# A change to a kernel

A Trainium2 kernel in raw Bass. Each change is traced through the code before it is run; then its result is given, and at the end why.

## The inputs

From the reference program:

~~~python
kernel_name = 'mk_adaln_d2_jaxref_r8_20d611'
~~~

The reference program's inputs, by name, type and shape:

~~~text
L0_attn_x: float32 [8, 256, 256]
L0_attn_Wq: float32 [256, 256]
L0_attn_Wk: float32 [256, 64]
L0_attn_Wv: float32 [256, 64]
L0_attn_Wo: float32 [256, 256]
L0_ffn_W1: float32 [1024, 256]
L0_ffn_W2: float32 [256, 1024]
L0_ffn_W3: float32 [1024, 256]
L0_c: float32 [8, 256]
L0_wmod: float32 [256, 1536]
L1_attn_Wq: float32 [256, 2048]
L1_attn_bq: float32 [2048]
L1_attn_Wk: float32 [256, 128]
L1_attn_bk: float32 [128]
L1_attn_Wv: float32 [256, 128]
L1_attn_bv: float32 [128]
L1_attn_Wo: float32 [2048, 256]
L1_attn_bo: float32 [256]
L1_ffn_gate_w: float32 [16, 256]
L1_ffn_w13: float32 [16, 352, 256]
L1_ffn_w2: float32 [16, 256, 176]
L1_ffn_sw13: float32 [704, 256]
L1_ffn_sw2: float32 [256, 352]
L1_c: float32 [8, 256]
L1_wmod: float32 [256, 1536]
~~~

## The kernel

This version passes the check below. Parts that the changes do not touch are left out, as marked.

~~~python
from contextlib import ExitStack
import concourse.bass as bass
from concourse import mybir
import numpy as np
F32 = mybir.dt.float32
F32R = mybir.dt.float32r
BF16 = mybir.dt.bfloat16
I32 = mybir.dt.int32
ALU = mybir.AluOpType
ACT = mybir.ActivationFunctionType
AX = mybir.AxisListType
P = 128
NB = 8
T = 256
D = 256
KC = D // P
TT = T // P
KV = 8
REP = 4
DH = 8
HID = 1024
HT = HID // P
EXP = 16
TOPK = 6
INNER = 176
SHARED = 2 * INNER
HALVES = 2 * EXP
SHH = 4
CHAIN_AT = 4
LATE_AT = 10
PROBS_AT = 8192
WIDE = 2 * INNER
WCOLS = WIDE + D
HK = INNER // 2
REGION = NB * T
NTOK = NB * T
PAIRS = NTOK * TOPK
NT = PAIRS // P + EXP
NSH = NB * TT * 2
NTT = NB * TT
SUMS = 3
C_IDX, C_W = D, D + 1
ROW = 288
XROWS = EXP * REGION + P
AROWS = NTOK + P
HEADS1 = 16
SC0 = DH ** -0.5
SC1 = 1.0 / 128
EPS = 1e-5
MASK = -1e38
# ... lines 51 to 57 stand in the diff
C_ID, C_HAD, C_MASK, C_COS, C_SIN = 0, P, 2 * P, 3 * P, 3 * P + T
C_ONES = C_SIN + T
C_ALL = C_ONES + 1
S_Q = C_ALL
S_K = S_Q + REP * 2 * P
S_ALL = S_K + 2 * 2 * P
def shape_constants():
    c = np.zeros((P, S_ALL), np.float32)
    c[:, C_ID:C_ID + P] = np.eye(P)
    had = np.ones((1, 1), np.float32)
    while had.shape[0] < P:
        had = np.block([[had, had], [had, -had]])
    c[:, C_HAD:C_HAD + P] = had
    t = np.arange(P)
    c[:, C_MASK:C_MASK + P] = np.where(t[None, :] > t[:, None], MASK, 0.0)
    theta = (1.0 / np.float32(10000.0) ** (np.arange(0, DH, 2, dtype=np.float32) / DH)).astype(np.float32)
    freqs = np.outer(np.arange(T, dtype=np.float32), theta).astype(np.float32)
    d = np.arange(P) % DH
    c[:, C_COS:C_COS + T] = np.cos(freqs).T[d % (DH // 2)]
    c[:, C_SIN:C_SIN + T] = np.sin(freqs).T[d % (DH // 2)] * np.where(d < DH // 2, -1.0, 1.0)[:, None]
    for g in range(4):
        for d in range(DH):
            for r in range(REP):
                row = 32 * g + DH * r + d
                q = S_Q + r * 2 * P + 32 * g + d
                c[row, q] = c[row, q + DH] = 1.0
                c[row, q + P + 2 * DH] = 1.0
            for h in range(2):
                row = 32 * h + DH * g + d
                k = S_K + h * 2 * P + 32 * g + d
                c[row, k] = c[row, k + 2 * DH] = 1.0
                c[row, k + P + DH] = 1.0
        c[32 * g + 3 * DH:32 * g + 3 * DH + 2, C_ONES] = 1.0
# ... lines 91 to 104 stand in the diff
    pad = np.zeros((P, ROW), np.float32)
    pad[:, C_IDX] = NTOK + t
    return b, f, pad
def spread(ap, axis, n):
    shape = list(ap.shape)
    shape[axis] = n
    return ap.to_broadcast(shape)
def wait(eng, sem, b, per, n):
    v = b * per + n
    if v > 0:
        eng.wait_ge(sem, v)
class Order:
    def __init__(self, sem):
        self.sem, self.n = sem, 0
    def __call__(self, eng, ins):
        self.n += 1
        ins.then_inc(self.sem, 1)
        eng.wait_ge(self.sem, self.n)
def a_bank(u):
    return 4 if u < NTT else u % 2
def g_bank(q):
    return 2 if q % 2 == 0 else 5
def h_bank(q):
    return 6 if q < NSH or q % 2 else 3
def y_bank(u):
    return 7 if u < NTT or u % 2 else 4
def tile_of(q):
    return q // 2 if q < NSH else q - NSH + NTT
def same_bank(q, bank):
    p = q - 1
    while p >= 0 and bank(p) != bank(q):
        p -= 1
    return p
def adaln_two_layers(nc, x, consts, routeb, routef, padrows, cT, wmod, wq, wk, wv, wo, w13, w2, wk1, wv1, bcol1, wo1,
                     bo1, gate, moe, gate_rows, hs, xs, acc, out):
    ctx = ExitStack()
    with ctx:
        def sb(name, shape, dt=F32):
            return ctx.enter_context(nc.sbuf_tensor(name, shape, dt))
# ... lines 144 to 153 left out
        WV1 = sb("wv1", [P, KC, P])
        BC1 = sb("bias_kv1", [P, 2])
        WO1 = sb("wo1_summed", [P, D])
        BO1 = sb("bo1", [P, D])
        GW = sb("gate_w", [P, KC, EXP])
        CT = sb("cond_T", [P, 2, KC, NB])
        CS = sb("cond_silu", [P, 2, KC, NB])
        MODC = sb("mod_cols", [P, 2, NB, 8])
        GB_ = [sb("gate_b_attn", [P, D]), sb("gate_b_ffn", [P, D])]
        LMX = sb("r_max", [P, TT])
        SE = sb("r_exp", [P, TT, EXP])
        ZZ = sb("r_sum", [P, TT])
        RZ = sb("r_rsum", [P, TT])
        S18 = sb("r_scores", [P, TT, EXP + 2])
        M8 = sb("r_top8", [P, TT, 8])
        RP = sb("r_replaced", [P, TT, EXP + 2])
        CW = sb("r_combine", [P, TT, EXP])
        WS = sb("r_wsum", [P, TT])
        SEL = sb("r_selected", [P, TT, EXP], BF16)
        PO = sb("r_place", [P, TT, EXP])
        MP = sb("r_places", [P, TT, 8])
        CNT = sb("r_counts", [P, NB + 1, EXP], BF16)
        SC = sb("r_selected_both", [P, EXP], BF16)
        IDB = sb("ident_bf16", [P, P], BF16)
        HALF = sb("minus_half", [P, TT])
        ST, MV, VE, RS = ([[sb(f"{n}{l}{w}", [P] + shape) for w in "af"] for l in range(2)] for n, shape in (
            ("bn", [TT, 6]), ("mv", [TT, 2]), ("ve", [TT]), ("rstd", [TT])))
        with nc.sbuf_tensor("tile_onehot", [P, NT, EXP], BF16) as OH, nc.sbuf_tensor("tile_y", [P, 4, D], F32) as YS, \
                nc.sbuf_tensor("tile_index", [P, NT], I32) as IX:
            OHT = YS[:, :, :].rearrange("p a d -> p (a d)").bitcast(BF16)[:, 0:NT * EXP].rearrange(
                "p (i e) -> p i e", e=EXP)
        XN = [sb("xn_attn", [P, TT, D]), sb("xn_ffn", [P, TT, D])]
        HTT = [sb("hT_attn", [P, KC, T]), sb("hT_ffn", [P, KC, T])]
        HFH = sb("hT_ffn_high", [P, KC, T], F32R)
        HFL = sb("hT_ffn_low", [P, KC, T], F32R)
# ... lines 189 to 195 stand in the diff
        TE = sb("tile_ends", [P, 4, EXP])
        TS = sb("tile_sums", [P, 4])
        def slot(j, per):
            def of(j):
                return 1 if j % 3 == 0 and j == per - 1 else j % 3
            before = j - 1
            while of(before % per) != of(j):
                before -= 1
            return of(j), before
        ACCR = aliased("acc_rows", [P, NB, SUMS, TT * D])
        WALL = aliased("moe_weights", [P, HALVES, 2, WCOLS], F32R)
        RAWS = [(0, SHH), (SHH, LATE_AT), (10, 14), (14, 18), (18, 22), (22, 26), (26, 30), (30, 32)]
        with ExitStack() as over:
            RAW = [over.enter_context(nc.sbuf_tensor(f"moe_raw{lo}", [P, hi - lo, 2, WCOLS], F32)) for lo, hi in RAWS]
        def raw_half(n):
            i = max(i for i, (lo, _) in enumerate(RAWS) if lo <= n)
            return RAW[i][:, n - RAWS[i][0], 1, :]
        WE = WALL[:, :, :, :].rearrange("p (e k) h c -> p e (k h c)", k=2)
        with ExitStack() as over:
            over.enter_context(nc.sbuf_tensor("chain_start", [P, CHAIN_AT * 2 * WCOLS], F32))
            def s1(name, shape, dt=F32):
                return over.enter_context(nc.sbuf_tensor(name, shape, dt))
            XN2 = s1("xn_1", [P, TT, D])
            HT2 = s1("hT_1", [P, KC, T])
            L1B = s1("attn1", [P, 3, T])
            HR = s1("token_rows", [P, 2, TT, ROW])
            GB2 = s1("gate_b_1", [P, D])
            SM = s1("softmax1", [P, 8])
        KT1, VT1, OT1 = L1B[:, 0, :], L1B[:, 1, :], L1B[:, 0, :]
        V1 = L1B[:, 2, :].rearrange("p (i d) -> p i d", i=TT)
        NM1, NMB1, DEN1, RDN1 = SM[:, 0:2], SM[:, 2:4], SM[:, 4:6], SM[:, 6:8]
        layer0 = ExitStack()
        SETUP = layer0.enter_context(nc.sbuf_tensor("setup_area", [P, 10 * 2 * WCOLS], F32))
        WMOD = SETUP[:, 0:6144].rearrange("p (l k n) -> p l k n", l=2, k=KC)
        WO1RAW = SETUP[:, 0:4096].rearrange("p (h d) -> p h d", h=HEADS1)
# ... lines 231 to 273 left out
        WKEEP = sb("moe_all", [P, HALVES, 2, WCOLS], F32R)
        XT = sb("tile_rows", [P, 4, ROW])
        YB = [sb(f"shared_y{i}", [P, D]) for i in range(2)]
        RFL = sb("route_tables", [P, F_ALL - F_ROW])
        CMP = YS[:, 0, :].rearrange("p (e f) -> p e f", e=EXP)
        CC = RFL[:, F_LT - F_ROW:F_LT - F_ROW + NT]
# ... lines 280 to 297 left out
        RANK = B_RT[:, 2 * EXP:4 * EXP]
# ... lines 299 to 319 left out
        (cs_ready, mod_ps, mod_sb, modT_ps, modc_ready, gr_ready, w2_ps, w2_ping, w2_done, w2_split, w13_split,
         wo1_done, wo1_ps, consts_ready, late_high, early_done) = (sem(n) for n in (
            "cond_ready", "mod_in_psum", "mod_in_sbuf", "modT_in_psum", "mod_cols_ready", "gate_rows_ready",
            "w2_in_psum", "w2_evacuated", "w2_ready", "w2_split", "w13_split", "wo1_ready", "wo1_in_psum", "consts_ready",
            "late_high", "early_done"))
        late_low = sem("late_low")
# ... lines 326 to 379 left out
        NLATE = HALVES - LATE_AT
        def late_at(q):
            n = q - 6
            return LATE_AT + n if 0 <= n < NLATE else None
        LAST_AT = [-4, -3, -2, -1, 0, 1, 7, 8, 9, 10]
# ... lines 385 to 387 left out
        def _(sp):
# ... lines 389 to 405 left out
            sp.dma_start(BO1[:, :], spread(bo1.rearrange("(a d) -> a d", a=1), 0, P)).then_inc(ld_rest, 16)
            sp.dma_start(GW[:, :, :], gate).then_inc(ld_rest, 16)
            sp.dma_start(TRI1[:, :], routeb.bitcast(BF16)).then_inc(ld_route, 16)
            sp.dma_start(RF[:, :], routef[:, 0:F_ROW]).then_inc(ld_route, 16)
# ... lines 410 to 414 left out
            def gate_row(layer, side, b):
# ... lines 416 to 418 left out
                sp.dma_start(to[:, :], spread(gate_rows[layer, b:b + 1, side, :], 0, P)).then_inc(n["gate_in"], 16)
# ... lines 420 to 423 left out
            def turn0(ia, jf, nxt):
# ... lines 425 to 428 left out
                if ia == 1:
# ... lines 430 to 432 left out
                    sp.dma_start(RAW[0][:, :, 1, :], moe[:, HALVES:HALVES + SHH, :]).then_inc(ld_early, 16)
# ... lines 434 to 453 left out
            sp.dma_start(RFL[:, :], routef[:, F_ROW:F_ALL]).then_inc(ld_route, 16)
# ... lines 455 to 498 left out
            for i in range(4, NT):
                load_tile(i)
                if i % 8 == 0 and i // 8 - 3 in range(NB):
# ... lines 502 to 504 left out
                    sp.dma_start(GBALL[:, b, :], spread(gate_rows[1, b:b + 1, 1, :], 0, P)).then_inc(gates_stored, 16)
            for h in range(SUMS):
                sp.wait_ge(added[h], 16 * len(range(h, NT, SUMS)))
# ... lines 508 to 516 left out
        def _(po):
            order = Order(pool_steps)
            order(po, po.memset(HALF[:, :], -0.5))
            def norm(layer, which, b):
# ... lines 521 to 523 left out
                wait(po, m["mv"], b, 1, 1)
                wait(po, m["xn"], b, 1, 0)
                order(po, po.tensor_scalar(ve[:, :], mv[:, :, 1], EPS, None, ALU.add))
                po.tensor_tensor(rs[:, :], ve[:, :], HALF[:, :], ALU.pow).then_inc(m["rstd"], 1)
            def low_tile(j, b, per, high, low):
                i, _ = slot(j, per)
                wait(po, s[high], b, per, j + 1)
                po.tensor_tensor(HL[i][:, :], HB[i][:, :], HH[i][:, :].bitcast(F32), ALU.subtract)\
                    .then_inc(s[low], 1)
            def setup_splits():
                po.wait_ge(w2_split, 1)
                po.tensor_tensor(W2LO[:, :, :], W2F[:, :, :], W2HI[:, :, :].bitcast(F32), ALU.subtract)\
                    .then_inc(w2_split, 1)
                po.wait_ge(w13_split, 1)
                po.tensor_tensor(W13L[:, :, :, :], W13RAW[:, :, :, :], W13H[:, :, :, :].bitcast(F32), ALU.subtract)\
                    .then_inc(w13_split, 1)
            def early(n):
                po.wait_ge(ld_early, 16)
                hi = WALL[:, n, 0, :]
                po.tensor_copy(hi, raw_half(n)).then_inc(early_done, 1)
                po.wait_ge(early_done, 2 * n + 1)
                po.tensor_tensor(WALL[:, n, 1, :], raw_half(n), hi.bitcast(F32), ALU.subtract).then_inc(early_done, 1)
            def send(b, k):
                par = b % 2
                po.wait_ge(s["placed"], b + 1)
                po.wait_ge(s["row_done"], b + 1)
                po.wait_ge(s["row_set"], b + 1)
                if b == 0:
                    po.wait_ge(rows_ready, 16 * (NB + 2 * SUMS))
                for tt in range(TT):
                    po.indirect_dma_start(xs[:, :], bass.IndirectOffsetOnAxis(ap=IDX[par][:, tt, k:k + 1], axis=0),
                                          HR[:, par, tt, :], None).then_inc(sent[par], 16)
            def turn0(ia, jf, nxt):
# ... lines 557 to 571 left out
                if 2 <= ia < 2 + SHH:
                    early(ia - 2)
                tile(3)
                def causal(g, part, count):
                    pr = PR[g % 4][:, 0:4 * T].rearrange("p (r t) -> p r t", r=REP)[:, :, 0:P] if part == 0 else \
                        PR[g % 4][:, 4 * T:6 * T].rearrange("p (r t) -> p r t", r=REP)
                    wait(po, s["exp_done"], ia, 2 * KV, count)
                    po.affine_select(out=pr, in_=pr, compare_op=ALU.is_ge, fill=0.0, base=0,
                                     pattern=[[0, REP], [1, P]], channel_multiplier=-1).then_inc(s["masked"], 1)
                for g in range(KV):
                    if g % 2 == 0:
                        causal(g, 0, 2 * g + 2)
                    else:
                        causal(g - 1, 1, 2 * g + 1)
                        causal(g, 1, 2 * g + 1)
                        causal(g, 0, 2 * g + 2)
                    if g == 0 and c1 is not None:
                        norm(1, "attn", c1)
                    if g in POOL0_CTX:
                        tile(POOL0_CTX[g])
                    if g == 2 and nxt is not None:
                        norm(0, "attn", nxt)
                if c2 is not None:
                    for k in range(3):
                        send(c2, k)
                tile(7)
            norm(0, "attn", 0)
            layer0_turns(turn0)
            norm(0, "ffn", NB - 1)
            norm(1, "ffn", B5)
            norm(1, "attn", A7)
            for i in range(3 * HT):
                if i % 3 == 2:
                    low_tile(i // 3, NB - 1, HT, "high", "low")
                if i in (5, 8, 11):
                    send(B5 - 1, 3 + (i - 5) // 3)
            norm(1, "ffn", A7)
            send(B5, 0)
            norm(1, "attn", B7)
            for k in range(1, TOPK):
                send(B5, k)
            for k in range(4):
                send(B6, k)
# ... lines 615 to 622 stand in the diff
                po.wait_ge(s["y1_done"], u + 1)
                if i == 0:
                    for par in range(2):
                        po.wait_ge(sh_stored[par], 16 * NTT // 2)
                if i >= SUMS:
                    po.wait_ge(added[i % SUMS], 16 * (i // SUMS))
                po.indirect_dma_start(acc[i % SUMS][:, :], bass.IndirectOffsetOnAxis(ap=IX[:, i:i + 1], axis=0),
                                      YS[:, i % 4, :], None, compute_op=ALU.add).then_inc(added[i % SUMS], 16)
        @block.scalar
        def _(act):
            act.dma_start(xs[EXP * REGION:XROWS, :], padrows).then_inc(rows_ready, 16)
            for h in range(SUMS):
                act.dma_start(acc[h][NTOK:AROWS, :], padrows[:, 0:D]).then_inc(rows_ready, 16)
            for h in range(1, SUMS):
                act.dma_start(acc[h][0:NTOK, :].rearrange("(n p) d -> p n d", p=P),
                              spread(padrows[:, 0:D].rearrange("p (a d) -> p a d", a=1), 1, NTT)).then_inc(rows_ready, 16)
            def init_rows(b):
                n = EXP // NB * REGION
                act.dma_start(xs[b * n:(b + 1) * n, :].rearrange("(n q r) c -> n q (r c)", q=16, r=8),
                              spread(padrows.rearrange("(a q r) c -> a q (r c)", a=1, q=16), 0, n // P)).then_inc(rows_ready, 16)
            act.wait_ge(ld_x, 32)
            nc.scalar.activation(CS[:, :, :, :], CT[:, :, :, :], ACT.Tanh, scale=0.5).then_inc(act_setup, 1)
            act.wait_ge(w2_ps, 1)
            nc.scalar.activation(W2PING.rearrange("p a d -> p (a d)"), PS[:, 4:8, :].rearrange("p b n -> p (b n)"),
                                 ACT.Copy, scale=1.0 / 64).then_inc(w2_ping, 1)
            def high_weights():
                act.wait_ge(ld_selqk, 16)
                nc.scalar.activation(SELQ[:, :, :, :], SELQK[:, 0:S_K - S_Q].rearrange("p (r h n) -> p r h n", r=REP, h=2),
                                     ACT.Copy)
                nc.scalar.activation(SELK[:, :, :, :], SELQK[:, S_K - S_Q:S_ALL - S_Q].rearrange("p (c h n) -> p c h n", c=2, h=2),
                                     ACT.Copy).then_inc(act_setup, 1)
                act.wait_ge(w2_done, 1)
                nc.scalar.activation(W2HI[:, :, :], W2F[:, :, :], ACT.Copy).then_inc(w2_split, 1)
            def split_hT(layer, b):
                m = L[layer]["ffn"]
                wait(act, m["hT"], b, 1, 1)
# ... lines 659 to 824 left out
            def tile_high(q):
# ... lines 826 to 828 left out
                nc.scalar.activation(HH[q % 3][0:HK, :], BK[h_bank(q)][0:HK, 0:T], ACT.Copy,
                                     scale=0.5 if q < NSH else 1.0).then_inc(s["high"], 1)
            def tile_y(u):
                q = 2 * u + 1 if u < NTT else u - NTT + NSH
# ... lines 833 to 843 left out
            def x_high(u):
                act.wait_ge(s["xT_ps"], u + 1)
                if u >= 2:
                    used = 2 * (u - 2) + 1 if u - 2 < NTT else u - 2 - NTT + NSH
                    act.wait_ge(s["gu_ps"], G0 + used + 1)
                nc.scalar.activation(HFH[:, u % 2, :], BK[a_bank(u)][:, 0:D], ACT.Copy).then_inc(s["x_high"], 1)
            def high_half(n):
                nc.scalar.activation(WALL[:, n, 0, :], raw_half(n), ACT.Copy).then_inc(late_high, 1)
# ... lines 852 to 862 left out
            for q in range(-2, NSH + NT + 1):
                if q == -1:
                    act.wait_ge(L[0]["ffn"]["x_done"], NB)
                if q + 2 < NSH and q % 2 == 0:
                    x_high((q + 2) // 2)
                if NSH <= q + 2 < NSH + NT:
                    x_high(tile_of(q + 2))
                if 0 <= q + 1 < NSH + NT:
                    tile_tanh(q + 1)
                if 0 <= q < NSH + NT:
                    tile_high(q)
                if 0 <= q - 1 and (q - 1 >= NSH or q % 2 == 0):
# ... lines 875 to 882 left out
                if q == NSH - 10:
# ... lines 884 to 886 left out
                    act.dma_start(RAW[1][:, :, 1, :], moe[:, SHH:LATE_AT, :]).then_inc(ld_last, 16)
                if q == NSH + 1:
                    act.wait_ge(s["low"], G0 + NSH)
                    act.wait_ge(s["down_used"], G0 + NSH)
                    act.dma_start(RAW[0][:, :, 1, :], moe[:, 0:SHH, :]).then_inc(ld_last, 16)
                if q - NSH in LAST_AT:
                    n = LATE_AT - 1 - LAST_AT.index(q - NSH)
                    act.wait_ge(ld_last, 16 if n >= SHH else 32)
                    high_half(n)
        @block.vector
        def _(dve):
# ... lines 898 to 918 left out
            def norm(layer, which, b, to):
# ... lines 920 to 926 left out
                for tt in range(TT):
                    ins = dve.tensor_scalar(to[:, tt, :], xtile(b, tt), MV[layer][side][:, tt, 0:1],
                                            RS[layer][side][:, tt:tt + 1], ALU.subtract, ALU.mult)
                ins.then_inc(m["xn"], 1)
            def low_hT(layer, b):
                m = L[layer]["ffn"]
                wait(dve, m["hT_split"], b, 2, 1)
                dve.tensor_tensor(HFL[:, :, :], HTT[1][:, :, :], HFH[:, :, :].bitcast(F32), ALU.subtract)\
                    .then_inc(m["hT_split"], 1)
            def residual(b):
                m = L[0]["attn"]
                Y = XN[0][:, :, :]
                g = spread(GB_[0][:, :].rearrange("p (a d) -> p a d", a=1), 1, TT)
# ... lines 940 to 944 left out
            def ffn_residual(layer, b, Y, used, per, read, half):
                m = L[layer]["ffn"]
                if half != 1:
                    wait(dve, s[used], b, per, per)
                    wait(dve, m["gate_in"], b, 16, 16)
                    dve.tensor_tensor(Y, FO.rearrange("p (t d) -> p t d", t=TT),
                                      spread(GB_[1][:, :].rearrange("p (a d) -> p a d", a=1), 1, TT), ALU.mult)\
# ... lines 952 to 990 left out
            for h, src, dst in ((1, W2PING, W2RAW), (2, W2RAW, W2PING), (4, W2PING, W2F[:, :, :])):
# ... lines 992 to 994 left out
                ins = dve.tensor_tensor(o[:, :, 1, :], v[:, :, 0, :], v[:, :, 1, :], ALU.subtract)
# ... lines 996 to 1011 left out
            def low_qk(b, c):
                rows = P if c < 2 else 64
                wait(dve, s["qk_high"], b, 3, {2: 1, 0: 2, 1: 3}[c])
                dve.tensor_tensor(QL[0:rows, c, :], QR[0:rows, c, :], QH[0:rows, c, :].bitcast(F32),
                                  ALU.subtract).then_inc(s["qk_split"], 1)
# ... lines 1017 to 1026 left out
            def turn0(ia, jf, nxt):
# ... lines 1028 to 1042 left out
                def split_maxima(c):
# ... lines 1044 to 1047 left out
                    dve.tensor_tensor(NMS[:, :, c, 1, :, :], nm, NMS[:, :, c, 0, :, :].bitcast(F32), ALU.subtract)\
# ... lines 1049 to 1091 left out
                def contexts(n):
# ... lines 1093 to 1097 left out
                    for g in range(4):
                        ins = dve.tensor_tensor(
                            CX[:, tt, (4 * q + g) * 32:(4 * q + g + 1) * 32].rearrange("p (r d) -> p r d", r=REP),
                            v[:, g, :, 0:DH],
                            spread(rd[:, g, :].rearrange("p (r o) -> p r o", o=1), 2, DH), ALU.mult)
# ... lines 1103 to 1118 left out
                        mean(0, "attn", nxt)
                    if g == 4:
                        part("max", c1)
                    if g == 5 and nxt is not None:
                        norm(0, "attn", nxt, XN[0])
                keep(KV - 2)
                contexts(0)
                contexts(1)
                keep(KV - 1)
                contexts(2)
                contexts(3)
                part("softmax", c1)
                part("wo", c1)
                tile(7)
                if nxt is not None:
                    if prev is not None:
                        wait(dve, L[0]["ffn"]["x_done"], prev, 1, 1)
                    start0(nxt)
                part("wo_add", c1)
                residual(b)
            def gated(q):
                hid, bank = HB[q % 3][:, 0:INNER], BK[g_bank(q)]
                dve.wait_ge(s["tanh"], G0 + q + 1)
                dve.scalar_tensor_tensor(hid, hid, 1.0, bank[:, 0:INNER], ALU.add, ALU.mult).then_inc(s["act1"], 1)
                dve.wait_ge(s["act1"], q + 1)
                if q < NSH:
                    dve.tensor_tensor(hid, hid, bank[:, INNER:WIDE], ALU.mult).then_inc(s["hid"], 1)
                else:
                    i = q - NSH
                    dve.wait_ge(s["weighted"], i + 1)
                    dve.scalar_tensor_tensor(hid, hid, CC[:, i:i + 1], bank[:, INNER:WIDE], ALU.mult, ALU.mult)\
                        .then_inc(s["hid"], 1)
            def tile_low(q):
                dve.wait_ge(s["high"], G0 + q + 1)
                hi, ps = HH[q % 3][0:HK, :].bitcast(F32), BK[h_bank(q)][0:HK, 0:T]
                if q < NSH:
# ... lines 1155 to 1164 stand in the diff
                wait(dve, s["lg_ps"], b, 1, 1)
                dve.tensor_reduce(LMX[:, :], B_RT[:, 0:TT * EXP].rearrange("p (t e) -> p t e", t=TT), AX.X, ALU.max,
                                  negate=True).then_inc(s["lmax"], 1)
            def route(b, st):
                wait(dve, s["lexp"], b, TT, TT)
                st(dve, dve.reciprocal(RZ[:, :], ZZ[:, :]))
                for tt in range(TT):
                    ins = dve.tensor_scalar(S18[:, tt, 0:EXP], SE[:, tt, :], RZ[:, tt:tt + 1], None, ALU.mult)
                st(dve, ins)
                for tt in range(TT):
                    ins = dve.max(M8[:, tt, :], S18[:, tt, 0:EXP])
                st(dve, ins)
                st(dve, dve.memset(M8[:, :, TOPK:8], -1.0))
                for tt in range(TT):
                    ins = dve.match_replace(RP[:, tt, :], M8[:, tt, :], S18[:, tt, :], -2.0)
                st(dve, ins)
            def route2(b, st):
                st(dve, dve.tensor_scalar(SEL[:, :, :], RP[:, :, 0:EXP], -1.5, None, ALU.is_lt))
                st(dve, dve.tensor_tensor(SC[:, :], SEL[:, 0, :], SEL[:, 1, :], ALU.add))
                dve.tensor_tensor(CNT[:, b + 1, :], CNT[:, b, :], SC[:, :], ALU.add).then_inc(s["selected"], 1)
            def row_weights(b, st):
                st(dve, dve.tensor_tensor(CW[:, :, :], S18[:, :, 0:EXP], SEL[:, :, :], ALU.mult))
                st(dve, dve.tensor_reduce(WS[:, :], CW[:, :, :], AX.X, ALU.add))
                st(dve, dve.tensor_scalar(WS[:, :], WS[:, :], 1e-20, None, ALU.add))
                st(dve, dve.reciprocal(WS[:, :], WS[:, :]))
                if b >= 2:
                    dve.wait_ge(sent[b % 2], 16 * TT * TOPK * (b // 2))
                    dve.wait_ge(kept[b % 2], 16 * (b // 2))
                for tt in range(TT):
                    row = HR[:, b % 2, tt, :]
                    dve.tensor_copy(row[:, C_IDX:C_IDX + 1], RF[:, F_TOK + TT * b + tt:F_TOK + TT * b + tt + 1])
                    ins = dve.tensor_scalar(row[:, C_W:C_W + EXP], CW[:, tt, :], WS[:, tt:tt + 1], 0.5, ALU.mult, ALU.mult)
                ins.then_inc(s["row_set"], 1)
            def place(b, st):
                dve.wait_ge(s["rank_ps"], b + 1)
                base = spread(RF[:, F_BASE:F_BASE + EXP].rearrange("p (a e) -> p a e", a=1), 1, TT)
                st(dve, dve.tensor_tensor(PO[:, :, :], RANK.rearrange("p (t e) -> p t e", t=TT), base, ALU.add))
                st(dve, dve.tensor_tensor(PO[:, :, :], PO[:, :, :], SEL[:, :, :], ALU.mult))
                for tt in range(TT):
                    ins = dve.max(MP[:, tt, :], PO[:, tt, :])
                st(dve, ins)
                dve.tensor_scalar(IDX[b % 2][:, :, :], MP[:, :, :], -1.0, None, ALU.add).then_inc(s["placed"], 1)
            def tables(st):
                dve.wait_ge(s["rank_ps"], NB)
                dve.wait_ge(ld_route, 48)
                off = F_ROW
                step_ = RFL[:, F_STEP - off:F_STEP - off + EXP].rearrange("p (a j) -> p a j", a=1)
                lt = RFL[:, F_LT - off:F_LT - off + EXP * EXP].rearrange("p (e f) -> p e f", e=EXP)
                tiles, ends, starts, done = (TE[:, i, :] for i in range(4))
                st(dve, dve.tensor_tensor(CMP[:, :, :], spread(COUNT.rearrange("p (e a) -> p e a", a=1), 2, EXP),
                                          spread(step_, 1, EXP), ALU.is_gt))
                st(dve, dve.tensor_reduce(tiles, CMP[:, :, :], AX.X, ALU.add))
                st(dve, dve.tensor_tensor(CMP[:, :, :], spread(tiles.rearrange("p (a e) -> p a e", a=1), 1, EXP), lt, ALU.mult))
                st(dve, dve.tensor_reduce(ends, CMP[:, :, :], AX.X, ALU.add))
                st(dve, dve.tensor_tensor(starts, ends, tiles, ALU.subtract))
            def tables2(st):
                off = F_ROW
                col = RFL[:, F_COL - off:F_COL - off + 1]
                tiles, ends, starts, done = (TE[:, i, :] for i in range(4))
                st(dve, dve.tensor_scalar(done, ends, col, None, ALU.is_le))
                st(dve, dve.tensor_reduce(TS[:, 0:1], done, AX.X, ALU.add))
                st(dve, dve.tensor_tensor(done, done, tiles, ALU.mult))
                st(dve, dve.tensor_reduce(TS[:, 1:2], done, AX.X, ALU.add))
                st(dve, dve.tensor_scalar(TS[:, 2:3], TS[:, 0:1], float(REGION // P), col, ALU.mult, ALU.add))
                st(dve, dve.tensor_tensor(TS[:, 2:3], TS[:, 2:3], TS[:, 1:2], ALU.subtract))
                st(dve, dve.tensor_scalar(TAB[:, 0:1], TS[:, 2:3], float(P), float(EXP * REGION), ALU.mult, ALU.min))
# ... lines 1231 to 1238 stand in the diff
                    st(dve, dve.tensor_tensor(OHT, at, ends, ALU.is_ge))
                if n == 2:
                    dve.tensor_tensor(OH[:, :, :], OH[:, :, :], OHT, ALU.subtract).then_inc(s["onehot"], 1)
                    dve.wait_ge(s["onehot"], 1)
            def chain(what, b):
                if what == "mean":
                    mean(1, "attn", b)
                if what == "norm":
                    if b == 0:
                        dve.wait_ge(wo1_done, 1)
                        order(dve, dve.memset(S18[:, :, :], -1.0))
                        order(dve, dve.memset(CNT[:, 0, :], 0.0))
                        order(dve, dve.memset(HR[:, :, :, :], 0.0))
                        dve.wait_ge(ld_route, 32)
                    norm(1, "attn", b, x1(b))
                if what == "max":
                    wait(dve, s["s1_ps"], b, 1, 1)
                    order(dve, dve.tensor_reduce(NM1, bank1("scores", b).rearrange("p (t i) -> p t i", t=TT), AX.X, ALU.max,
                                                 negate=True))
                    dve.tensor_scalar(NMB1, NM1, SC1, None, ALU.mult).then_inc(s["nmb1"], 1)
                if what == "softmax":
                    wait(dve, s["exp1"], b, TT, TT)
                    order(dve, dve.reciprocal(RDN1, DEN1))
                if what == "wo":
                    wait(dve, s["wo1_ps"], b, 1, 1)
                    for tt in range(TT):
                        ins = dve.scalar_tensor_tensor(x1(b)[:, tt, :], bank1("wo", b)[:, tt * D:(tt + 1) * D],
                                                       RDN1[:, tt:tt + 1], BO1[:, :], ALU.mult, ALU.add)
                    ins.then_inc(s["wo1_read"], 1)
                if what == "wo_add":
                    Y, m = x1(b)[:, :, :], L[1]["attn"]
                    wait(dve, s["wo1_read"], b, 1, 1)
                    wait(dve, m["gate_in"], b, 16, 16)
                    order(dve, dve.tensor_tensor(Y, Y, spread(GB2[:, :].rearrange("p (a d) -> p a d", a=1), 1, TT), ALU.mult))
                    dve.tensor_tensor(xboth(b), xboth(b), Y, ALU.add).then_inc(m["x_done"], 1)
# ... lines 1274 to 1291 left out
                if what in ("from_start", "past_end", "onehot"):
                    onehot(order, ("from_start", "past_end", "onehot").index(what))
            start0(0)
            layer0_turns(turn0)
            mean(0, "ffn", NB - 1)
            norm(0, "ffn", NB - 1, XN[1])
            residual0(NB - 2)
            low_hT(0, NB - 1)
            for i in range(3 * HT):
                if i % 3 == 1:
                    hidden0(NB - 1, i // 3)
                for what, b in FIN_DVE.get(i, ()):
                    chain(what, b)
            def weight(i):
                u = NTT + i
                dve.wait_ge(ld_tile[u % 4], 16 * (u // 4 + 1))
                w = XT[:, u % 4, C_W:C_W + EXP]
                dve.tensor_tensor_reduce(w, w, OH[:, i, :], 1.0, 0.0, ALU.mult, ALU.add, CC[:, i:i + 1])
                dve.tensor_copy(IX[:, i:i + 1], XT[:, u % 4, C_IDX:C_IDX + 1]).then_inc(s["weighted"], 1)
            def x_low(u):
                dve.wait_ge(s["x_high"], u + 1)
                dve.tensor_tensor(HFL[:, u % 2, :], BK[a_bank(u)][:, 0:D], HFH[:, u % 2, :].bitcast(F32), ALU.subtract)\
                    .then_inc(s["x_low"], 1)
            x_low(0)
            residual0(NB - 1)
            for q in range(-2, NSH + NT):
                if -2 < q < NSH - 2 and q % 2 == 0:
                    x_low((q + 2) // 2)
                if NSH <= q + 2 < NSH + NT:
                    x_low(tile_of(q + 2))
                    weight(q + 2 - NSH)
                if 0 <= q + 1 < NSH + NT:
                    gated(q + 1)
                if 0 <= q:
                    tile_low(q)
                for what, b in SH_DVE.get(q, ()):
# ... lines 1328 to 1336 stand in the diff
                dve.wait_ge(ld_acc[b // 2], 32 * SUMS)
                for h in range(1, SUMS):
                    order(dve, dve.tensor_tensor(a0, a0, ACCR[:, b, h, :], ALU.add))
                v = a0.rearrange("p (t d) -> p t d", t=TT)
                order(dve, dve.tensor_tensor(v, v, spread(GBALL[:, b:b + 1, :], 1, TT), ALU.mult))
                dve.tensor_tensor(xboth(b), xboth(b), v, ALU.add).then_inc(s["tail_dve"], 1)
        @block.tensor
        def _(pe):
            mm = nc.tensor.matmul
            def xnT(layer, which, b, bank, src=None):
                side = 0 if which == "attn" else 1
                m = L[layer][which]
                wait(pe, m["xn"], b, 1, 1)
                for k in range(KC):
                    for tt in range(TT):
                        ins = nc.tensor.transpose(bank[:, k * T + tt * P:k * T + (tt + 1) * P],
                                                  (XN[side] if src is None else src)[:, tt, k * P:(k + 1) * P], ident)
                ins.then_inc(m["xnT"], 1)
            def product3(out, terms, low_ready=None):
                first = True
                for mi, wi in ((0, 0), (0, 1), (1, 0)):
                    if mi == 1 and low_ready is not None:
                        low_ready()
                    for n, (w, m) in enumerate(terms):
                        last = mi == 1 and n == len(terms) - 1
                        ins = mm(out, w[wi], m[mi], start=first, stop=last)
                        first = False
                return ins
            def mod_rows(l, c):
                for k in range(KC):
                    ins = mm(B_MOD[l][c][0:NB, :], CS[:, l, k, :], WMOD[:, l, k, c * 512:(c + 1) * 512],
                             start=(k == 0), stop=(k == KC - 1))
                ins.then_inc(mod_ps, 1)
            def mod_cols(l):
                pe.wait_ge(mod_sb, 3 * l + 3)
                for a in range(2):
                    for sc in range(2):
                        for k in range(KC):
                            col = (3 * a + sc) * D + k * P
                            at = ((a * 2 + sc) * KC + k) * NB
                            ins = nc.tensor.transpose(B_MODT[l][:, at:at + NB], MODR[:, col:col + P], ident[0:NB, 0:NB])
# ... lines 1378 to 1438 left out
            def chain(what, b, after=None, count=None):
# ... lines 1440 to 1499 left out
                if what == "rank":
# ... lines 1501 to 1504 left out
                    for tt in range(TT):
                        at = RANK[:, tt * EXP:(tt + 1) * EXP]
                        mm(at, TRI1[:, 0:P], SEL[:, tt, :], start=True, stop=False)
                        if tt == 1:
                            mm(at, TRI1[:, P:2 * P], SEL[:, 0, :], start=False, stop=False)
                        ins = mm(at, TRI1[:, P:2 * P], CNT[:, b, :], start=False, stop=True)
                    if b == NB - 1:
                        ins = mm(COUNT, TRI1[:, P:2 * P], CNT[:, NB, :], start=True, stop=True)
                    ins.then_inc(s["rank_ps"], 1)
            def turn0(ia, jf, nxt):
# ... lines 1515 to 1559 left out
                def scores(n):
# ... lines 1561 to 1564 left out
                    for gg in range(4):
# ... lines 1566 to 1577 left out
                        mm(bank, IDB[:, :], spread(mk, 1, heads), start=True, stop=False, skip_group_check=True)
# ... lines 1579 to 1636 left out
                def st(out, g, chunk):
                    c, R = g // 4, slice(32 * (g % 4), 32 * (g % 4) + 3 * DH + 2)
                    if chunk < 2:
                        ins = mm(out, KST[R, c, 0:P], QST[R, c, 2 * chunk:2 * chunk + 2, :], start=True, stop=True)
                    else:
                        ins = mm(out, KST[R, c, P:T], QST[R, c, :, P:T], start=True, stop=True)
                    return ins
# ... lines 1644 to 1730 left out
            def gate_up(q, expert):
# ... lines 1732 to 1738 left out
                if q < NSH:
                    half = q % 2
                    if q < 2:
                        pe.wait_ge(early_done, 2 * SHH)
                    w = lambda k, lo: WALL[:, 2 * half + k, lo, 0:WIDE]
# ... lines 1744 to 1755 left out
            def tile_down(q, expert):
# ... lines 1757 to 1763 left out
                if q < NSH:
                    half = q % 2
                    first, last = half == 0, half == 1
                    w = lambda k, lo: WALL[0:HK, 2 * half + k, lo, WIDE:WCOLS]
# ... lines 1768 to 1770 left out
                terms(BK[y_bank(u)][:, 0:D], x, w, first, last).then_inc(s["down_used"], 1)
            def xT(u):
                pe.wait_ge(ld_tile[u % 4], 16 * (u // 4 + 1))
                b = same_bank(u, a_bank)
                if b >= 0:
                    pe.wait_ge(s["x_low"], b + 1)
                for k in range(KC):
                    ins = nc.tensor.transpose(BK[a_bank(u)][:, k * P:(k + 1) * P], XT[:, u % 4, k * P:(k + 1) * P], ident)
                ins.then_inc(s["xT_ps"], 1)
            proj_k(0)
            proj_v(0)
            layer0_turns(turn0)
            pe.wait_ge(wo1_done, 1)
            down0(NB - 2, HT - 3)
            down0(NB - 2, HT - 2)
            down0(NB - 2, HT - 1)
            xnT(0, "ffn", NB - 1, GUP[1])
            gu0(NB - 1, 0)
            pe.wait_ge(s["wo_read"], NB)
            for i in range(3 * HT):
                j = i // 3
                if i % 3 == 0 and j + 1 < HT:
                    gu0(NB - 1, j + 1)
                if i % 3 == 1 and j > 0:
                    down0(NB - 1, j - 1)
                for what, b in FIN_PE.get(i, ()):
                    chain(what, b)
            xT(0)
            down0(NB - 1, HT - 1)
            experts = {}
            for q in range(-2, NSH + NT + 1):
                i = q - NSH
                if q == 0:
                    pe.wait_ge(L[0]["ffn"]["x_done"], NB)
                if -2 < q < NSH - 2 and q % 2 == 0:
                    xT((q + 2) // 2)
# ... lines 1807 to 1815 stand in the diff
                    chain(what, b)
                if NSH <= q + 2 < NSH + NT:
                    if i == -2:
                        pe.wait_ge(s["tab_ready"], 1)
                    experts[i + 2] = pe.value_load(TAB[i + 2:i + 3, 1:2], min_val=0, max_val=EXP - 1)
                if 0 <= q < NSH + NT:
                    hid_back(q)
                if 0 <= q - 1:
                    tile_down(q - 1, experts.pop(i - 1, None))
def kernel(**inputs):
    import concourse.bacc as bacc
    from concourse.bass_utils import run_bass_kernel_spmd
    nc = bacc.Bacc("TRN2", target_bir_lowering=False, num_devices=1)
    a = {k: np.asarray(v) for k, v in inputs.items()}
    def swapped(w):
        w = w.reshape(D, -1, 2, DH // 2)
        return w[:, :, ::-1, :].reshape(D, -1)
    def rows(*parts):
        w = np.stack(parts)
        return w.reshape(len(parts), -1, P, w.shape[-1]).transpose(2, 1, 0, 3)
    def one(w):
        return rows(w)[:, :, 0, :]
    w13 = np.concatenate([a["L1_ffn_w13"], a["L1_ffn_sw13"].reshape(2, 2, INNER, D).transpose(1, 0, 2, 3)
                          .reshape(2, WIDE, D)])
    down = np.concatenate([a["L1_ffn_w2"], a["L1_ffn_sw2"].reshape(D, 2, INNER).transpose(1, 0, 2)])
    halves = np.zeros((EXP + 2, KC, P, WCOLS), w13.dtype)
    halves[:, :, :, 0:WIDE] = w13.transpose(0, 2, 1).reshape(EXP + 2, KC, P, WIDE)
    halves[:, :, 0:HK, WIDE:] = down.transpose(0, 2, 1).reshape(EXP + 2, KC, HK, D)
    halves = np.concatenate([halves[EXP - 1::-1], halves[EXP:]])
    routeb, routef, padrows = route_constants()
    arrays = {
        "x": a["L0_attn_x"].reshape(NB * T, D),
        "consts": shape_constants(),
        "routeb": routeb,
        "routef": routef,
        "padrows": padrows,
# ... lines 1852 to 1861 left out
        "bcol1": np.stack([a["L1_attn_bk"], a["L1_attn_bv"]], axis=1),
# ... lines 1863 to 1865 left out
        "moe": halves.reshape(HALVES + SHH, P, WCOLS).transpose(1, 0, 2),
    }
    arrays = {f"in_{k}": np.ascontiguousarray(v) for k, v in arrays.items()}
    args = [nc.dram_tensor(k, v.shape, mybir.dt.from_np(v.dtype), kind="ExternalInput").ap() for k, v in arrays.items()]
# ... lines 1870 to 1877 left out
~~~

## The check

Each version is built for the chip and then run in the instruction-level simulator with its race detector on. The run must end, and the outputs must be finite and agree with the reference within bounds. A version can fail by a data race, a semaphore race, a deadlock, NaN or inf, wrong values, a read of memory that it has not written, or a refusal by the build. The simulator fills memory that was never written with NaN and refuses most reads of bytes that still belong to an earlier tile.

## Change 1, to the kernel above

~~~diff
--- before.py
+++ after.py
@@ -51,7 +51,7 @@
 BF16_ONE = 0x3f80
 F_BASE, F_TOK = 0, EXP
 F_ROW = F_TOK + NB * TT
-F_LT = F_ROW + NT
+F_LT = F_ROW
 F_STEP = F_LT + EXP * EXP
 F_COL = F_STEP + EXP
 F_ALL = F_COL + 1
@@ -91,14 +91,14 @@
     return c
 def route_constants():
     t = np.arange(P)
-    b = np.zeros((P, 2 * P), np.uint16)
+    b = np.zeros((P, 2 * P + NT), np.uint16)
     b[:, 0:P] = np.where(t[:, None] < t[None, :], BF16_ONE, 0)
     b[:, P:2 * P] = BF16_ONE
+    b[:, 2 * P:] = (np.arange(NT, dtype=np.float32).view(np.uint32) >> 16).astype(np.uint16)
     f = np.zeros((P, F_ALL), np.float32)
     e = np.arange(EXP)
     f[:, F_BASE:F_BASE + EXP] = e * REGION + 1
     f[:, F_TOK:F_TOK + NB * TT] = t[:, None] + P * np.arange(NB * TT)[None, :]
-    f[:, F_ROW:F_ROW + NT] = np.arange(NT)
     f[:, F_LT:F_LT + EXP * EXP] = (e[None, :] <= e[:, None]).astype(np.float32).reshape(-1)
     f[:, F_STEP:F_STEP + EXP] = P * e
     f[:, F_COL] = t
@@ -189,7 +189,7 @@
         HB = [sb(f"hid{i}", [P, T]) for i in range(3)]
         HH = [sb(f"hid_high{i}", [P, T], F32R) for i in range(3)]
         HL = [sb(f"hid_low{i}", [P, T], F32R) for i in range(3)]
-        TRI1 = sb("rank_rows", [P, 2 * P], BF16)
+        TRI1 = sb("rank_rows", [P, 2 * P + NT], BF16)
         RF = sb("route_base", [P, F_ROW])
         IDX = [sb(f"places{i}", [P, TT, 8], I32) for i in range(2)]
         TAB = sb("tile_table", [P, 2], I32)
@@ -615,8 +615,16 @@
             norm(1, "ffn", B7)
             for k in range(4, TOPK):
                 send(B6, k)
+            def low_half(n):
+                po.wait_ge(late_high, n - LATE_AT + 1)
+                po.tensor_tensor(WALL[:, n, 1, :], raw_half(n), WALL[:, n, 0, :].bitcast(F32), ALU.subtract)\
+                    .then_inc(early_done, 1)
+            for n in range(LATE_AT, LATE_AT + 10, 2):
+                low_half(n)
             for k in range(TOPK):
                 send(B7, k)
+            for n in range(LATE_AT + 10, HALVES, 2):
+                low_half(n)
             for i in range(NT):
                 u = NTT + i
                 po.wait_ge(s["weighted"], i + 1)
@@ -1155,10 +1163,8 @@
                     dve.scalar_tensor_tensor(HL[q % 3][0:HK, :], ps, 0.5, hi, ALU.mult, ALU.subtract).then_inc(s["low"], 1)
                 else:
                     dve.tensor_tensor(HL[q % 3][0:HK, :], ps, hi, ALU.subtract).then_inc(s["low"], 1)
-            lows = [0]
-            def low_half(n):
-                lows[0] += 1
-                dve.wait_ge(late_high, lows[0])
+            def low_half(n, made):
+                dve.wait_ge(late_high, made)
                 dve.tensor_tensor(WALL[:, n, 1, :], raw_half(n), WALL[:, n, 0, :].bitcast(F32), ALU.subtract)\
                     .then_inc(late_low, 1)
             def max2(b):
@@ -1231,8 +1237,10 @@
                 st(dve, dve.tensor_scalar(TS[:, 3:4], TS[:, 0:1], float(EXP - 1), -1.0, ALU.min, ALU.mult))
                 dve.tensor_scalar(TAB[:, 1:2], TS[:, 3:4], float(EXP - 1), None, ALU.add).then_inc(s["tab_ready"], 1)
             def onehot(st, n):
-                at = spread(RFL[:, 0:NT].rearrange("p (i a) -> p i a", a=1), 2, EXP)
-                ends, starts = (spread(TE[:, i:i + 1, :], 1, NT) for i in (1, 2))
+                at = spread(TRI1[:, 2 * P:2 * P + NT].rearrange("p (i a) -> p i a", a=1), 2, EXP)
+                if n == 0:
+                    st(dve, dve.tensor_copy(SEL[:, :, :], TE[:, 1:3, :]))
+                ends, starts = (spread(SEL[:, i:i + 1, :], 1, NT) for i in (0, 1))
                 if n == 0:
                     st(dve, dve.tensor_tensor(OH[:, :, :], at, starts, ALU.is_ge))
                 if n == 1:
@@ -1328,9 +1336,11 @@
                     chain(what, b)
                 n = late_at(q)
                 if n is not None:
-                    low_half(n)
+                    if n % 2:
+                        low_half(n, n - LATE_AT + 1)
                 if q - NSH in LAST_AT:
-                    low_half(LATE_AT - 1 - LAST_AT.index(q - NSH))
+                    made = LAST_AT.index(q - NSH)
+                    low_half(LATE_AT - 1 - made, NLATE + made + 1)
             dve.wait_ge(gates_stored, 16 * (2 + NB))
             for b in range(NB):
                 a0 = ACCR[:, b, 0, :]
@@ -1807,9 +1817,10 @@
                 if NSH <= q + 2 < NSH + NT:
                     xT(tile_of(q + 2))
                 if i == -1:
-                    pe.wait_ge(late_low, NLATE)
+                    pe.wait_ge(late_low, NLATE // 2)
+                    pe.wait_ge(early_done, 2 * SHH + NLATE // 2)
                 if i == LAST_USED:
-                    pe.wait_ge(late_low, HALVES)
+                    pe.wait_ge(late_low, NLATE // 2 + LATE_AT)
                 if 0 <= q + 1 < NSH + NT:
                     gate_up(q + 1, experts.get(i + 1))
                 for what, b in SH_PE.get(q, ()):
~~~

### Trace

1. The hunks, in order.
 - `F_LT = F_ROW`: shifts F_LT, F_STEP, F_COL and F_ALL down by NT.
 - `route_constants`: `b` gains NT columns holding 0..NT-1 as bf16 bits; `f` loses its F_ROW columns.
 - `TRI1`: becomes `[P, 2 * P + NT]` bf16.
 - Pool: a new `low_half` for even n from 10, five before `send(B7, k)` and the rest after it; semaphores `late_high` (wait) and `early_done` (increment).
 - Vector `low_half(n, made)`: takes its wait value from the caller.
 - `onehot`: `at` comes from TRI1; `ends` and `starts` come from `SEL`, filled by a new copy of `TE[:, 1:3, :]`.
 - Vector main loop: only odd late n, then the ten last halves with explicit counts.
 - PE: waits on `late_low` 11, `early_done` 19, and later `late_low` 21.

2. Constants. PAIRS = 2048*6 = 12288, so NT = 96 + 16 = 112. NSH = 32, NTT = 16, HALVES = 32, NLATE = 22, F_ROW = 16 + 16 = 32. Now F_LT = 32, F_STEP = 288, F_COL = 304, F_ALL = 305. RFL has 273 columns, and its load `routef[:, F_ROW:F_ALL]` also has 273. RF takes `routef[:, 0:F_ROW]`, still 32 columns.

3. Does `CC = RFL[:, F_LT - F_ROW:F_LT - F_ROW + NT]` now overlay something live? It is RFL columns 0..111, the first 112 of the 256 columns of `lt`. Before, it was 112..223, also the first 112 columns of `lt`. `step_` is at 256..271 and `col` at 272, both outside. `lt` is read in `tables`; CC is first written by `weight(0)`, at q = 30, where OH is already needed. OH needs `ends` from `tables`, so any order that feeds `weight` puts the `lt` reads first on the same queue, with `st` waits between. The old row numbers at RFL 0..111 are no longer read, because `at` moved. Closed.

4. The TRI1 tail. `b` is uint16 of shape (128, 368), and `b[:, 2 * P:]` receives a 112-long row, broadcast. An fp32 integer up to 111 needs at most 7 significant bits, so `>> 16` loses nothing. `sp.dma_start(TRI1[:, :], routeb.bitcast(BF16))` moves both whole arrays, 368 columns on each side. PE still uses columns 0:P and P:2P only. Who orders the DVE read of the tail? `tables` does `dve.wait_ge(ld_route, 48)`, and the three printed loads on `ld_route` (TRI1, RF, RFL) give 48 in total. The Trainium skill's DMA page says an intermediate count proves nothing while the full one does; 48 is the full count. Closed.

5. Space. TRI1 grows by 224 bytes and RFL shrinks by 448. The allocations between them move by 224, a multiple of 32, and aliases built by reserving and reopening a range move together. The total cannot be formed because allocations are left out; the growth is small.

6. `SEL` as the home of `ends` and `starts`. SEL is `[P, TT, EXP]` bf16 with TT = 2; `TE[:, 1:3, :]` is `[P, 2, EXP]` fp32: shapes match, and the Vector engine converts on write. Index 0 is TE row 1 (ends) and index 1 is TE row 2 (starts), agreeing with `for i in (0, 1)` unpacked as `ends, starts`. Values: each expert has ceil(count/128) tiles and the sum is at most 112, so every bf16 value is exact. Comparisons are therefore unchanged, and both operands and output are bf16 in SBUF.

7. Does the copy overwrite SEL while another reader needs it? PE reads SEL in the rank matmuls; for batch 7 the last of them carries `rank_ps`, reaching 8, and `tables` waits `rank_ps` NB before any of this. Matmuls finish in program order, so the earlier reads are done too. The Vector reads are in `route2`, `row_weights` and `place`. Each reader goes through `st`, which waits for completion. The remaining question is whether `place` or `row_weights` for batch 7 is queued after `from_start`. The SH_DVE table that decides this is left out. What is printed does not put either of them behind the onehot steps; this stays as a residual risk.

8. Is SEL ready for its three uses? At n == 0 the copy goes through `st`, so `Order` waits for it before the `is_ge` reads. At n == 1 SEL still holds ends: the only other writer is `route2`, and by `rank_ps` 8 all eight batches have been routed. n == 2 does not read SEL. TE rows 1 and 2 are written by `tables` under `st`, and `tables2` writes only row 3. Closed.

9. Pool's new subtraction. Output `WALL[:, n, 1, :]` is F32R, inputs are `raw_half(n)` and the bitcast high half, all in SBUF: the same form as the second instruction of `early`. No PSUM operand, so the ban on GpSimd touching PSUM is not met. `raw_half(n)` is named as slot 1 of its half and the subtraction is elementwise at matching positions, so an in-place overlap is one-for-one. Each Q7 core keeps to its own 16 partitions.

10. Wait values for late halves. ACT's `high_half` increments `late_high` once each. The old Vector code counted n = 10 as 1 and n = 31 as 22, then n = 9..0 as 23..32. New Pool: n = 10 waits 1, n = 18 waits 9, n = 30 waits 21. New Vector: n = 11 (q = 7) waits 2, n = 21 waits 12, n = 31 (q = 27) waits 22. For the last ten, index 0 gives n = 9 and `made` 23; index 9 gives n = 0 and 32. All equal the former counts. ACT's high copy of a half comes behind its wait for the load of that half's raw data, so waiting on `late_high` also orders the raw data for Pool.

11. Increment totals. Pool loops: 10, 12, 14, 16, 18 (five), then 20..30 (six), 11 in all. `early` gives 2 × 4 = 8. So `early_done` ends at 19 = `2 * SHH + NLATE // 2`. Vector odd n: 11..31, 11 increments, equal to `NLATE // 2`; plus ten gives 21 = `NLATE // 2 + LATE_AT`. Both PE waits are reachable. Any unseen waiter on `late_low` above 21 would hang, but no printed line has one.

12. Can mixed increments meet a wait wrongly? `early_done` is raised by Pool alone, in queue order. PE's `early_done` 8 for q < 2 needs all the early ones, since the late ones are queued behind them and behind `late_high`. PE's 11 on `late_low` at i = -1: could last-half increments stand in for odd ones? The odd ones come at q = 7..27 and the last ones from q = 28, all on DVE's strict FIFO, so the first 11 are the odd halves. Closed.

13. Deadlock. Pool now holds `send(B7, k)` behind `late_high` 9. By the Vector schedule n = 18 belongs to q = 14; ACT's placement is left out. ACT's load of RAW[1] comes at q = 22, and its waits are left out; if it waits for B7's sends, of the high halves they need only the ninth, earlier in ACT's late sequence. Does anything earlier need B7's sends? `row_weights` waits on sends two batches back, and there is no batch 8. Routed rows are used by PE from q = 30. Pool's remaining halves need `late_high` up to 21, before LAST_AT begins at q = 28; PE waits for them at q = 31. Afterwards Pool waits `weighted`, which Vector raises from q = 30, with no wait on Pool's halves. No cycle in the printed lines.

14. Weighing. Values, counts and shapes all agree, and no fault has been found. The riskiest new access is the overwrite of SEL by `tensor_copy(SEL[:, :, :], TE[:, 1:3, :])`; against PE it is closed by `dve.wait_ge(s["rank_ps"], NB)`, against Vector by queue order in a table left out. The forecast is a pass.

Verdict before the run: it passes the check (chance of passing: 86 in 100).

### Result

The version passed the check. It also gave the right result on a Trainium2 chip.

## Why change 1 passed

A near version failed with a semaphore race:

~~~text
SemaphoreRace: PE (I-15873) waits for semaphore $151 late_low >= 22, which can be met by Pool (I-3077) (incremented it to 3), Pool (I-3079) (incremented it to 4), Pool (I-3081) (incremented it to 5), Pool (I-3083) (incremented it to 7), Pool (I-3085) (incremented it to 9), Pool (I-3141) (incremented it to 11), Pool (I-3143) (incremented it to 13), Pool (I-3145) (incremented it to 15), Pool (I-3147) (incremented it to 17), Pool (I-3149) (incremented it to 19) and also by Pool (I-3077) (incremented it to 3), Pool (I-3079) (incremented it to 4), Pool (I-3081) (incremented it to 5), Pool (I-3083) (incremented it to 7), Pool (I-3085) (incremented it to 9), Pool (I-3141) (incremented it to 11), Po [cut]
~~~

From that version to this one:

~~~diff
--- before.py
+++ after.py
@@ -619,5 +619,5 @@
                 po.wait_ge(late_high, n - LATE_AT + 1)
                 po.tensor_tensor(WALL[:, n, 1, :], raw_half(n), WALL[:, n, 0, :].bitcast(F32), ALU.subtract)\
-                    .then_inc(late_low, 1)
+                    .then_inc(early_done, 1)
             for n in range(LATE_AT, LATE_AT + 10, 2):
                 low_half(n)
@@ -1818,7 +1818,8 @@
                     xT(tile_of(q + 2))
                 if i == -1:
-                    pe.wait_ge(late_low, NLATE)
+                    pe.wait_ge(late_low, NLATE // 2)
+                    pe.wait_ge(early_done, 2 * SHH + NLATE // 2)
                 if i == LAST_USED:
-                    pe.wait_ge(late_low, HALVES)
+                    pe.wait_ge(late_low, NLATE // 2 + LATE_AT)
                 if 0 <= q + 1 < NSH + NT:
                     gate_up(q + 1, experts.get(i + 1))
~~~

The place where this could most easily break is the PE wait at `i == -1`, which must cover all 22 late halves now that Pool makes the 11 even ones and Vector the 11 odd ones.

In the near version both engines raised `late_low`, and PE waited for `late_low >= 22`. The message reports that different sets of increments can meet that wait. It names Pool instructions and is cut before any Vector one. Likely the substitutes are Vector's last-half increments: those of q = 28, 29 and 30 can come before this wait is met, while `gated(32)` at q = 31 needs the `gate_up(32)` that PE issues after it. So 22 could be reached as 11 + 3 + 8, with up to three of Pool's halves still missing. PE would then read low weights not yet written.

In this version Pool raises `early_done`, which no other printed engine raises. `pe.wait_ge(early_done, 2 * SHH + NLATE // 2)` asks for 19, Pool's full total of 8 + 11. `late_low` has Vector alone, whose first 11 increments are the odd halves, so `pe.wait_ge(late_low, NLATE // 2)` can be met one way only. The later 21 is Vector's full total.

The rule, from the message and code: a counted wait is sound when only one set of increments can reach it. Before the split, Vector alone raised `late_low`, which protected the original 22.

The trace in hindsight. Step 12 decided it, with step 11's totals: 8 + 11 = 19 on `early_done` and 11 + 10 = 21 on `late_low` recount correctly. The result settles, for the simulator, step 7's doubt about `place` and `row_weights` against the SEL overwrite, which rested on the left-out SH_DVE table. It likewise settles step 13's deadlock question, which rested on ACT's left-out placement, and step 5's unformed space total. The chip run gave the right result as well.

To carry over. When part of a counted job moves to a second engine, check whether later increments from one engine can stand in for missing ones from the other at each intermediate wait. A separate semaphore for each engine, with each wait recounted, removes that substitution here.
